# A change to a kernel

A Trainium2 kernel in Tile for eight cores. Each change is traced through the code before it is run; then its result is given, and at the end why.

## The inputs

From the reference program:

~~~python
kernel_name = 'mk_seq_preln_d1_jaxref_r4_0dbe1c'
_drawn_inputs = setup_float32
def setup_float32(seed: int=0):
    np.random.seed(seed)
    _w = jnp.asarray
    def _L0_attn_setup():
        import jax, jax.numpy as jnp
        import numpy as np
        import math
        D_MODEL = 256
        NUM_HEADS = 16
        HEAD = D_MODEL // NUM_HEADS
        EPS = 1e-05
        def _layernorm(x, w, b):
            mean = jnp.mean(x, axis=-1, keepdims=True)
            var = jnp.var(x, axis=-1, keepdims=True)
            return (x - mean) * w / jnp.sqrt(var + EPS) + b
        key = jax.random.key(0)
        ks = jax.random.split(key, 5)
        x = jax.random.normal(ks[0], (2, 512, D_MODEL), dtype=jnp.float32)
        wq = jax.random.uniform(ks[1], (NUM_HEADS, D_MODEL, HEAD), dtype=jnp.float32) * 0.02
        wk = jax.random.uniform(ks[2], (NUM_HEADS, D_MODEL, HEAD), dtype=jnp.float32) * 0.02
        wv = jax.random.uniform(ks[3], (NUM_HEADS, D_MODEL, HEAD), dtype=jnp.float32) * 0.02
        wo = jax.random.uniform(ks[4], (D_MODEL, D_MODEL), dtype=jnp.float32) * 0.02
        ln_w = jnp.ones((D_MODEL,), dtype=jnp.float32)
        ln_b = jnp.zeros((D_MODEL,), dtype=jnp.float32)
        return {'x': x, 'ln_w': ln_w, 'ln_b': ln_b, 'wq': wq, 'wk': wk, 'wv': wv, 'wo': wo}
    _L0_attn_in = _L0_attn_setup()
    def _L0_ffn_setup():
        import jax, jax.numpy as jnp
        import numpy as np
        B, T, E, C, H, G = (2, 512, 8, 256, 512, 16)
        key = jax.random.key(0)
        ks = jax.random.split(key, 7)
        return {'hidden_states': jax.random.normal(ks[0], (B, T, C), jnp.float32), 'w_red': jax.random.normal(ks[1], (C, G), jnp.float32) * 0.02, 'wg': jax.random.normal(ks[2], (E, G), jnp.float32), 'W1': jax.random.normal(ks[3], (E, C, H), jnp.float32) * 0.02, 'b1': jax.random.normal(ks[4], (E, H), jnp.float32) * 0.02, 'W2': jax.random.normal(ks[5], (E, H, C), jnp.float32) * 0.02, 'b2': jax.random.normal(ks[6], (E, C), jnp.float32) * 0.02}
    _L0_ffn_in = _L0_ffn_setup()
    _d = {'L0_attn_x': _L0_attn_in['x'], 'L0_attn_ln_w': _L0_attn_in['ln_w'], 'L0_attn_ln_b': _L0_attn_in['ln_b'], 'L0_attn_wq': _L0_attn_in['wq'], 'L0_attn_wk': _L0_attn_in['wk'], 'L0_attn_wv': _L0_attn_in['wv'], 'L0_attn_wo': _L0_attn_in['wo'], 'L0_ffn_w_red': _L0_ffn_in['w_red'], 'L0_ffn_wg': _L0_ffn_in['wg'], 'L0_ffn_W1': _L0_ffn_in['W1'], 'L0_ffn_b1': _L0_ffn_in['b1'], 'L0_ffn_W2': _L0_ffn_in['W2'], 'L0_ffn_b2': _L0_ffn_in['b2']}
    _x0 = _d['L0_attn_x']
    _d['L0_attn_x'] = jax.random.normal(jax.random.fold_in(jax.random.key(0), 1), (8, 1024, 256), dtype=_x0.dtype)
    del _x0
    return _d
def setup_float32(seed=0):
    import zlib
    import numpy as np
    out = dict(_drawn_inputs(seed))
    spreads = {'L0_attn_ln_w': (1.0, 0.6), 'L0_attn_ln_b': (0.0, 0.404)}
    factors = {'L0_attn_wq': 8.0,
     'L0_attn_wk': 8.0,
     'L0_attn_wv': 8.0,
     'L0_attn_wo': 8.0,
     'L0_ffn_w_red': 7.83,
     'L0_ffn_wg': 7.818,
     'L0_ffn_W1': 7.767,
     'L0_ffn_b1': 64.0,
     'L0_ffn_W2': 7.547,
     'L0_ffn_b2': 200.0}
    for name, (base, spread) in spreads.items():
        noise = np.random.default_rng([zlib.crc32(name.encode()), seed]).standard_normal(out[name].shape)
        drawn = base * np.exp(spread * noise) if base else spread * noise
        out[name] = jnp.asarray(drawn.astype(out[name].dtype))
    for name, factor in factors.items():
        out[name] = (out[name] * factor).astype(out[name].dtype)
    return out
def setup_inputs():
    return {k: jnp.asarray(v).astype(jnp.bfloat16) for k, v in setup_float32(0).items()}
~~~

## The kernel

This version passes the check below.

~~~python
import ml_dtypes
import numpy as np
from concourse import mybir
F32 = mybir.dt.float32
BF = mybir.dt.bfloat16
U32 = mybir.dt.uint32
I32 = mybir.dt.int32
U16 = mybir.dt.uint16
ACT = mybir.ActivationFunctionType
ALU = mybir.AluOpType
AX = mybir.AxisListType
ENG = mybir.EngineType
NT = 8
SHIFT = 55.0
GROUPS = [[0, 1, 2, 3, 4], [5, 6, 7]]
SENDS = [[0, 1, 2, 3, 4], [5, 6], [7]]
MAGIC = float(0x5F3759DF)
def input_shard_spec():
    return {"L0_attn_x": (("core_a", "core_b", "hbm"), None, None)}
def _consts():
    c = np.zeros((128, 418), np.float32)
    c[:, 0:128] = np.eye(128)
    c[:, 160:192] = 8.0
    c[:, 224:256] = 8.0
    for t in range(128):
        c[t, 256 + (127 - t) // 4] = 16.0 ** ((127 - t) % 4)
    c[0, 288:416] = 1.0
    for p in range(128):
        c[p, 416 + (p // 16) % 2] = 0.25
    return c.astype(ml_dtypes.bfloat16)
def kernel(tc, ins, outs):
    nc = tc.nc
    x = ins["L0_attn_x"]
    out = outs[0]
    ctab = nc.inline_tensor(_consts(), name="ctab")
    with (
        tc.sbuf_pool(name="const", bufs=1) as cp,
        tc.sbuf_pool(name="work", bufs=2) as wp,
        tc.sbuf_pool(name="prob", bufs=16) as pp,
        tc.psum_pool(name="ps_s", bufs=3) as pss,
        tc.psum_pool(name="ps_x", bufs=2) as psx,
        tc.manual_schedule(engines={ENG.PE, ENG.Activation, ENG.SP, ENG.DVE}),
    ):
        nc.scalar.preload_act_table_set("exp_and_others")
        x_sb = cp.tile([128, NT, 256], BF, name="x_sb")
        xr = x[0].rearrange("(i p) c -> p i c", p=128)
        ct = cp.tile([128, 418], BF, name="ct")
        lnw = cp.tile([128, 2], BF, name="lnw")
        lnb = cp.tile([128, 2], BF, name="lnb")
        wq = cp.tile([128, 2, 16, 16], BF, name="wq")
        wk = cp.tile([128, 2, 16, 16], BF, name="wk")
        wv = cp.tile([128, 2, 16, 16], BF, name="wv")
        wo = cp.tile([128, 2, 256], BF, name="wo")
        wred = cp.tile([128, 2, 16], BF, name="wred")
        wg = cp.tile([8, 16], BF, name="wg")
        w1s = cp.tile([128, 4, 4, 512], BF, name="w1s")
        w2s = cp.tile([128, 8, 4, 256], BF, name="w2s")
        b1s = cp.tile([128, 4, 512], BF, name="b1s")
        b2s = cp.tile([128, 4, 256], BF, name="b2s")
        ident, base8, cst, e1 = ct[:, 0:128], ct[:, 128:256], ct[:, 256:288], ct[:, 288:416]
        def load_heads(dst, src, kc):
            nc.sync.dma_start(out=dst[:, kc], in_=src[:, kc * 128:kc * 128 + 128, :].rearrange("h c e -> c h e"))
        nc.sync.dma_start(out=x_sb[:, 0:1, :], in_=xr[:, 0:1, :])
        nc.sync.dma_start(out=ct[:], in_=ctab[:, :])
        load_heads(wk, ins["L0_attn_wk"], 0)
        nc.sync.dma_start(out=x_sb[:, 1:4, :], in_=xr[:, 1:4, :])
        load_heads(wk, ins["L0_attn_wk"], 1)
        nc.sync.dma_start(out=lnw[:], in_=ins["L0_attn_ln_w"].rearrange("(k c) -> c k", c=128))
        nc.sync.dma_start(out=lnb[:], in_=ins["L0_attn_ln_b"].rearrange("(k c) -> c k", c=128))
        load_heads(wq, ins["L0_attn_wq"], 0)
        load_heads(wq, ins["L0_attn_wq"], 1)
        load_heads(wv, ins["L0_attn_wv"], 0)
        load_heads(wv, ins["L0_attn_wv"], 1)
        nc.sync.dma_start(out=x_sb[:, 4:8, :], in_=xr[:, 4:8, :])
        nc.sync.dma_start(out=wred[:], in_=ins["L0_ffn_w_red"].rearrange("(k c) g -> c k g", c=128))
        nc.sync.dma_start(out=wg[:], in_=ins["L0_ffn_wg"][:, :])
        nc.sync.dma_start(out=wo[:], in_=ins["L0_attn_wo"].rearrange("(k c) d -> c k d", c=128))
        nc.gpsimd.memset(b1s[:], 0.0)
        for g in range(2):
            nc.sync.dma_start(out=b1s[32 * g:32 * g + 1], in_=ins["L0_ffn_b1"][4 * g:4 * g + 4, :].unsqueeze(0))
        for g in range(4):
            ps = slice(32 * g, 32 * g + 32)
            e0, kk = 4 * (g % 2), g // 2
            for s in range(4):
                r0 = 64 * s + 32 * kk
                nc.sync.dma_start(out=w1s[ps, s], in_=ins["L0_ffn_W1"][e0:e0 + 4, r0:r0 + 32, :].rearrange("e q n -> q e n"))
        nc.gpsimd.memset(b2s[:], 0.0)
        for g in range(2):
            nc.sync.dma_start(out=b2s[32 * g:32 * g + 1], in_=ins["L0_ffn_b2"][4 * g:4 * g + 4, :].unsqueeze(0))
        for g in range(4):
            ps = slice(32 * g, 32 * g + 32)
            e0, kk = 4 * (g % 2), g // 2
            for s in range(8):
                r0 = 64 * s + 32 * kk
                nc.sync.dma_start(out=w2s[ps, s], in_=ins["L0_ffn_W2"][e0:e0 + 4, r0:r0 + 32, :].rearrange("e q n -> q e n"))
        zeros = cp.tile([128, 272], BF, name="zeros")
        nc.vector.memset(zeros[:], 0.0)
        va = cp.tile([128, NT, 16, 17], BF, name="va")
        nc.gpsimd.memset(va[:, :, :, 16:17], 1.0)
        zT = [[cp.tile([128, 2, 128], BF, name=f"zT{a}{b}") for b in range(2)] for a in range(2)]
        gT = [[cp.tile([128, 4, 128], BF, name=f"gT{a}{b}") for b in range(2)] for a in range(2)]
        for a in range(2):
            for b in range(2):
                o = slice(64 - 64 * b, 128 - 64 * b)
                nc.gpsimd.memset(zT[a][b][o], 0.0)
                nc.gpsimd.memset(gT[a][b][o], 0.0)
        st = cp.tile([128, NT, 6], F32, name="st")
        mv = cp.tile([128, NT, 2], F32, name="mv")
        ab = cp.tile([128, 2, NT], F32, name="ab")
        rr = cp.tile([128, 2, NT], F32, name="rr")
        r1p = cp.tile([128, NT], F32, name="r1p")
        m1 = cp.tile([128, NT], F32, name="m1")
        xn = cp.tile([128, NT, 256], BF, name="xn")
        yT = cp.tile([128, 2, NT * 128], BF, name="yT")
        qT = cp.tile([128, 4, NT * 128], BF, name="qT")
        kT = cp.tile([128, 2, NT * 128], BF, name="kT")
        lnwf = cp.tile([128, 2], F32, name="lnwf")
        lnbf = cp.tile([128, 2], F32, name="lnbf")
        msk = cp.tile([128, 2], F32, name="msk")
        ghl = cp.tile([128, 2, 16], BF, name="ghl")
        tags = cp.tile([128, NT, 32], U16, name="tags")
        l8 = cp.tile([128, NT, 8], F32, name="l8")
        score = cp.tile([128, NT], F32, name="score")
        x1 = cp.tile([128, NT, 256], F32, name="x1")
        at = cp.tile([128, NT, 256], BF, name="at")
        hs = cp.tile([128, NT, 512], F32, name="hs")
        gs = cp.tile([128, NT, 512], BF, name="gs")
        res = cp.tile([128, NT, 256], BF, name="res")
        every = [cp.tile([128, 8, len(g), 256], BF, name=f"every{a}") for a, g in enumerate(SENDS)]
        def rsqrt(eng, y, a, t, u):
            eng.tensor_scalar(y.bitcast(I32), a.bitcast(I32), -0.5, MAGIC, ALU.mult, ALU.add)
            for _ in range(3):
                eng.tensor_mul(t, y, y)
                if eng is nc.vector:
                    eng.scalar_tensor_tensor(u, a, -0.5, t, ALU.mult, ALU.mult)
                    eng.scalar_tensor_tensor(y, u, 1.5, y, ALU.add, ALU.mult)
                else:
                    eng.tensor_mul(u, a, t)
                    eng.tensor_scalar(u, u, -0.5, 1.5, ALU.mult, ALU.add)
                    eng.tensor_mul(y, u, y)
        def ln(t0, n, eng):
            ts = slice(t0, t0 + n)
            for i in range(t0, t0 + n):
                nc.vector.bn_stats(st[:, i, :], x_sb[:, i, :])
                nc.vector.bn_aggr(mv[:, i, :], st[:, i, :])
            eng.tensor_scalar_add(ab[:, 0, ts], mv[:, ts, 1], 1e-5)
            eng.tensor_scalar(ab[:, 1, ts], mv[:, ts, 1], 1.0 + 1e-5, 1e-10, ALU.mult, ALU.add)
            t = wp.tile([128, 2, n], F32, name=f"lt{n}")
            u = wp.tile([128, 2, n], F32, name=f"lu{n}")
            rsqrt(eng, rr[:, :, ts], ab[:, :, ts], t[:], u[:])
        def xnorm(i):
            nc.vector.tensor_scalar(xn[:, i, :], x_sb[:, i, :], mv[:, i, 0:1], rr[:, 1, i:i + 1], ALU.subtract, ALU.mult)
        def ln_rest(t0, n):
            yield seg(0, evac=0.41 * n, lat=3.5)
            ln(t0, n, nc.gpsimd)
            base(t0, n)
        def base(t0, n):
            ts = slice(t0, t0 + n)
            nc.gpsimd.tensor_scalar_add(r1p[:, ts], rr[:, 0, ts], 1.0)
            nc.gpsimd.tensor_mul(m1[:, ts], mv[:, ts, 0], rr[:, 0, ts])
            for i in range(t0, t0 + n):
                nc.gpsimd.tensor_scalar(x1[:, i, :], x_sb[:, i, :], r1p[:, i:i + 1], m1[:, i:i + 1], ALU.mult, ALU.subtract)
        use_s = [False]
        def ptile(shape, dt, name):
            if use_s[0]:
                return pss.tile(shape, dt, name=name, tag="s")
            return psx.tile(shape, dt, name=name, tag="x")
        def seg(pe, first=True, evac=None, busy=0.0, lat=0.0, cond=None, total=None):
            return dict(pe=pe, first=first, evac=evac, busy=busy, lat=lat, cond=cond, total=pe if total is None else total)
        def proj(i):
            cs = slice(i * 128, i * 128 + 128)
            yield seg(0.14, evac=0.51, cond=lambda: i in lndone)
            if i > 0:
                xnorm(i)
            tp = ptile([128, 2, 128], BF, "tp")
            for kc in range(2):
                nc.tensor.transpose(tp[:, kc, :], xn[:, i, kc * 128:(kc + 1) * 128], ident)
            for kc in range(2):
                nc.vector.tensor_scalar(yT[:, kc, cs], tp[:, kc, :], lnwf[:, kc:kc + 1], lnbf[:, kc:kc + 1], ALU.mult, ALU.add)
            for w, kind in ((wk, 0), (wq, 1)):
                yield seg(0.28, evac=0.33 if kind == 0 else 0.6)
                p = ptile([128, 2, 128], F32, "pj")
                for c in range(2):
                    for kc in range(2):
                        nc.tensor.matmul(p[:, c, :], w[:, kc, 8 * c:8 * c + 8, :].rearrange("p a b -> p (a b)"), yT[:, kc, cs], start=kc == 0, stop=kc == 1)
                if kind == 0:
                    nc.vector.tensor_copy(kT[:, :, cs], p[:])
                else:
                    nc.vector.tensor_mul(
                        qT[:, :, cs].rearrange("p (c a) t -> p c a t", a=2),
                        p[:].unsqueeze(2).to_broadcast([128, 2, 2, 128]),
                        msk[:].unsqueeze(1).unsqueeze(3).to_broadcast([128, 2, 2, 128]))
            yield seg(0.28, evac=0.33)
            p = ptile([128, 256], F32, "pv")
            for kc in range(2):
                nc.tensor.matmul(p[:], yT[:, kc, cs], wv[:, kc].rearrange("p a b -> p (a b)"), start=kc == 0, stop=kc == 1)
            nc.vector.tensor_copy(va[:, i, :, 0:16], p[:].rearrange("p (h e) -> p h e", h=16))
        def gate_weights():
            yield seg(0, evac=0.1, lat=5.0)
            identf = cp.tile([128, 128], F32, name="identf")
            nc.gpsimd.tensor_copy(identf[:], ident)
            wgf = cp.tile([8, 16], F32, name="wgf")
            wgsq = cp.tile([8, 16], F32, name="wgsq")
            ss = cp.tile([8, 2], F32, name="ss")
            rn = cp.tile([8, 1], F32, name="rn")
            t = cp.tile([8, 1], F32, name="gwt")
            u = cp.tile([8, 1], F32, name="gwu")
            wgn = cp.tile([8, 16], F32, name="wgn")
            wredf = cp.tile([128, 2, 16], F32, name="wredf")
            nc.vector.tensor_copy(wgf[:], wg[:])
            nc.vector.tensor_mul(wgsq[:], wgf[:], wgf[:])
            nc.vector.reduce_sum(ss[:, 0:1], wgsq[:], axis=AX.X)
            nc.gpsimd.tensor_scalar_max(ss[:, 1:2], ss[:, 0:1], 1e-8)
            rsqrt(nc.gpsimd, rn[:], ss[:, 1:2], t[:], u[:])
            nc.gpsimd.tensor_scalar_mul(wgn[:], wgf[:], rn[:])
            nc.gpsimd.tensor_copy(wredf[:], wred[:])
            yield seg(0.6, evac=0.45)
            gps = ptile([16, 512], F32, "gps")
            for kc in range(2):
                nc.tensor.transpose(gps[:, kc * 128:128 + kc * 128], wredf[:, kc, :], identf[:])
            nc.tensor.transpose(gps[:, 256:264], wgn[:], identf[0:8, 0:8])
            wT = cp.tile([16, 264], F32, name="wT")
            nc.vector.tensor_copy(wT[:], gps[:, 0:264])
            yield seg(0.3, evac=0.2)
            gp2 = ptile([128, 2, 8], F32, "gp2")
            for kc in range(2):
                nc.tensor.matmul(gp2[:, kc, :], wT[:, kc * 128:128 + kc * 128], wT[:, 256:264], start=True, stop=True)
            nc.vector.tensor_copy(ghl[:, :, 0:8], gp2[:])
            nc.vector.tensor_sub(ghl[:, :, 8:16], gp2[:], ghl[:, :, 0:8])
            gdone.append(1)
        gdone = []
        lndone = set()
        def divide(i, acc):
            av = acc[:].rearrange("p (h e) -> p h e", e=17)
            rl = wp.tile([128, 16], F32, name="rl")
            nc.vector.reciprocal(rl[:], av[:, :, 16])
            nc.vector.tensor_mul(at[:, i, :].rearrange("p (h e) -> p h e", h=16), av[:, :, 0:16], rl[:].unsqueeze(2).to_broadcast([128, 16, 16]))
        hdone = set()
        odone = set()
        def post(i):
            last = i == NT - 1
            yield seg(0.14, evac=0.2)
            tp = ptile([128, 2, 128], BF, "tpa")
            for kc in range(2):
                nc.tensor.transpose(tp[:, kc, :], at[:, i, kc * 128:(kc + 1) * 128], ident)
            aT = wp.tile([128, 2, 128], BF, name="aT")
            nc.vector.tensor_copy(aT[:], tp[:])
            yield seg(0.28, evac=0.34, busy=0.8 if last else 0.41, lat=0.4 if last else 3.0)
            ow = ptile([128, 256], F32, "ow")
            for kc in range(2):
                nc.tensor.matmul(ow[:], aT[:, kc, :], wo[:, kc, :], start=kc == 0, stop=kc == 1)
            nc.vector.tensor_add(x1[:, i, :], ow[:], x1[:, i, :])
            st2 = wp.tile([128, 6], F32, name="st2")
            mv2 = wp.tile([128, 2], F32, name="mv2")
            nc.vector.bn_stats(st2[:], x1[:, i, :])
            nc.vector.bn_aggr(mv2[:], st2[:])
            rs = wp.tile([128, 4], F32, name="rs")
            eng = nc.vector if last else nc.gpsimd
            eng.tensor_scalar_add(rs[:, 0:1], mv2[:, 1:2], 1e-5)
            rsqrt(eng, rs[:, 1:2], rs[:, 0:1], rs[:, 2:3], rs[:, 3:4])
            yield seg(0, evac=0.33)
            z = wp.tile([128, 256], BF, name="z")
            nc.vector.tensor_scalar(z[:], x1[:, i, :], mv2[:, 0:1], rs[:, 1:2], ALU.subtract, ALU.mult)
            yield seg(0.14, evac=0.4, cond=lambda: i < 2 or i - 2 in hdone)
            ze, zo = zT[i % 2]
            tp2 = ptile([128, 2, 128], BF, "tpz")
            for kc in range(2):
                nc.tensor.transpose(tp2[:, kc, :], z[:, kc * 128:(kc + 1) * 128], ident)
            nc.vector.tensor_copy(ze[0:64], tp2[0:64])
            nc.vector.tensor_copy(zo[64:128], tp2[64:128])
            yield seg(0.11, evac=0.15, busy=0.5, lat=0.2, cond=lambda: len(gdone) > 0)
            lg = ptile([128, 16], F32, "lg")
            for kc in range(2):
                for b, zz in enumerate((ze, zo)):
                    nc.tensor.matmul(lg[:], zz[:, kc, :], ghl[:, kc, :], start=kc + b == 0, stop=kc + b == 2)
            lo = wp.tile([128, 8], F32, name="lo")
            nc.vector.tensor_copy(lo[:], lg[:, 8:16])
            nc.vector.tensor_add(l8[:, i], lg[:, 0:8], lo[:])
            mx = wp.tile([128, 8], F32, name="mx")
            ix = wp.tile([128, 8], U32, name="ix")
            nc.vector.max_with_indices(mx[:], ix[:], l8[:, i])
            tb = wp.tile([128, 128], BF, name="tb")
            ixf = wp.tile([128, 1], F32, name="ixf")
            nc.vector.tensor_copy(ixf[:], ix[:, 0:1])
            nc.vector.tensor_scalar(tb[:], base8, ixf[:], None, ALU.add)
            nc.vector.tensor_scalar(l8[:, i], l8[:, i], mx[:, 0:1], None, ALU.subtract)
            yield seg(0.03, evac=0.1)
            tg = ptile([128, 32], F32, "tg")
            nc.tensor.matmul(tg[:], tb[:], cst, start=True, stop=True)
            nc.vector.tensor_copy(tags[:, i, :], tg[:])
            yield seg(0.55, total=1.4)
            h = ptile([128, 512], F32, "h")
            nc.tensor.matmul_sparse(h[:], e1, tags[:, i, :], b1s[:], start=True, stop=False)
            nc.tensor.matmul_sparse(h[:], ze[:, 0, :], tags[:, i, :], w1s[:, 0], start=False, stop=False)
            yield seg(0.55, first=False)
            nc.tensor.matmul_sparse(h[:], zo[:, 0, :], tags[:, i, :], w1s[:, 1], start=False, stop=False)
            nc.tensor.matmul_sparse(h[:], ze[:, 1, :], tags[:, i, :], w1s[:, 2], start=False, stop=False)
            yield seg(0.28, first=False, evac=0.6)
            nc.tensor.matmul_sparse(h[:], zo[:, 1, :], tags[:, i, :], w1s[:, 3], start=False, stop=True)
            if last:
                for hf in range(2):
                    nc.scalar.activation(gs[:, i, hf * 256:hf * 256 + 256], h[:, hf * 256:hf * 256 + 256], ACT.Gelu)
            else:
                nc.vector.tensor_copy(hs[:, i, :], h[:])
            hdone.add(i)
            if last:
                scores([i], True)
                push(second(i))
        def scores(grp, use_tanh):
            t0, n = grp[0], len(grp)
            ts = slice(t0, t0 + n)
            e = wp.tile([128, n, 8], F32, name=f"e{n}")
            se = wp.tile([128, n], F32, name=f"se{n}")
            if not use_tanh:
                nc.scalar.activation(e[:], l8[:, ts], ACT.Exp)
                nc.vector.reduce_sum(se[:], e[:], axis=AX.X)
            else:
                nc.scalar.activation(e[:], l8[:, ts], ACT.Tanh, scale=0.5)
                nc.vector.tensor_scalar(e[:], e[:], -1.0, 1.0, ALU.mult, ALU.add)
                nc.vector.reciprocal(e[:], e[:])
                nc.vector.reduce_sum(se[:], e[:], axis=AX.X)
                nc.vector.tensor_scalar(se[:], se[:], 2.0, -8.0, ALU.mult, ALU.add)
            nc.vector.reciprocal(score[:, ts], se[:])
        def gelu_group(gi):
            todo = GROUPS[gi] if gi == 0 else GROUPS[gi][:-1]
            t0, n = todo[0], len(todo)
            if gi == 0:
                scores(todo, False)
            nc.scalar.preload_act_table_set("gelu_and_others")
            T["act"] = max(T["act"], T["pe"]) + 1.4
            for i in todo:
                nc.scalar.activation(gs[:, i, :], hs[:, i, :], ACT.Gelu)
                T["act"] += 0.48
                push(second(i), T["act"] + 0.2)
            if gi == 1:
                scores(todo, True)
            if gi == 0:
                nc.scalar.preload_act_table_set("exp_and_others")
                T["act"] += 1.3
        def second(i):
            yield seg(0.28, evac=0.67, cond=lambda: i < 2 or i - 2 in odone)
            ge, go = gT[i % 2]
            tp = ptile([128, 4, 128], BF, "tpg")
            for s in range(4):
                nc.tensor.transpose(tp[:, s, :], gs[:, i, s * 128:(s + 1) * 128], ident)
            nc.vector.tensor_copy(ge[0:64], tp[0:64])
            nc.vector.tensor_copy(go[64:128], tp[64:128])
            yield seg(0.42, total=1.3)
            o = ptile([128, 256], F32, "o")
            nc.tensor.matmul_sparse(o[:], e1, tags[:, i, :], b2s[:], start=True, stop=False)
            for s in range(8):
                nc.tensor.matmul_sparse(o[:], gT[i % 2][s % 2][:, s // 2, :], tags[:, i, :], w2s[:, s], start=False, stop=s == 7)
                if s == 1 or s == 4:
                    yield seg(0.42, first=False, evac=None if s == 1 else 0.4)
            nc.vector.scalar_tensor_tensor(res[:, i, :], o[:], score[:, i:i + 1], x1[:, i, :], ALU.mult, ALU.add)
            odone.add(i)
            for gi, grp in enumerate(SENDS):
                if grp[-1] == i:
                    send(gi)
        def send(gi):
            grp = SENDS[gi]
            t0, n = grp[0], len(grp)
            ev = every[gi]
            with tc.collective(replica_groups=[list(range(8))], shared_outs=[ev[:]], sems=1) as cc:
                (recv,) = cc.sems
                cc.remote_dma_broadcast_einops(
                    ev[:].rearrange("p r a c -> p r (a c)"), res[:, t0:t0 + n].rearrange("p a c -> p (a c)"), remote_sem=recv, repeat="R p f -> S p R f")
                cc.wait_inc(recv, 16, acquire=[ev[:]])
            for r in range(8):
                nc.sync.dma_start(out=out[r, t0 * 128:(t0 + n) * 128, :].rearrange("(a p) c -> p a c", p=128), in_=ev[:, r])
        T = dict(pe=0.0, act=0.0, dve=0.0, pool=0.0)
        x_free = [0.0, 0.0]
        s_free = [0.0, 0.0, 0.0]
        queue = []
        SEM = 0.2
        class Item:
            pass
        def advance(e):
            try:
                e.desc = next(e.gen)
            except StopIteration:
                if e in queue:
                    queue.remove(e)
                e.desc = None
        def push(gen, ready=0.0, front=False):
            e = Item()
            e.gen, e.ready, e.bank = gen, ready, None
            if front:
                queue.insert(0, e)
            else:
                queue.append(e)
            e.desc = None
            advance(e)
            return e
        def options(e, allow_s):
            d = e.desc
            if d["cond"] is not None and not d["cond"]():
                return None
            if d["pe"] == 0:
                return max(e.ready - 0.2, 0.0), None
            if not d["first"]:
                return e.ready, e.bank
            m = 0 if x_free[0] <= x_free[1] else 1
            k = min(range(3), key=lambda a: s_free[a])
            if not allow_s or x_free[m] <= max(T["pe"], e.ready) or x_free[m] <= s_free[k]:
                return max(e.ready, x_free[m]), ("x", m)
            return max(e.ready, s_free[k]), ("s", k)
        def set_free(bank, t):
            (x_free if bank[0] == "x" else s_free)[bank[1]] = t
        def emit(e, start, bank):
            d = e.desc
            if d["pe"] > 0:
                e.bank = bank
                use_s[0] = bank[0] == "s"
                T["pe"] = max(T["pe"], start) + d["pe"]
                done = T["pe"]
            else:
                done = max(start, 0.0)
            if d["evac"] is not None:
                s0 = max(T["dve"], done + (SEM if d["pe"] > 0 else 0.0))
                T["dve"] = s0 + d["evac"] + d["busy"]
                if d["pe"] > 0:
                    set_free(bank, s0 + d["evac"] + SEM)
                e.ready = s0 + d["evac"] + d["busy"] + d["lat"] + SEM
            else:
                e.ready = done
                set_free(bank, 1e9)
            advance(e)
        def finish(e):
            while e.desc is not None:
                o = options(e, True)
                if o is None:
                    for f in list(queue):
                        if f.desc["pe"] == 0 and options(f, True) is not None:
                            emit(f, *options(f, True))
                    o = options(e, True)
                emit(e, *o)
            return e.ready
        def fill_once(limit, allow_s):
            best = None
            for e in list(queue):
                o = options(e, allow_s)
                if o is None:
                    continue
                start, bank = o
                d = e.desc
                if d["pe"] == 0:
                    if start <= T["dve"] + 0.1 and start <= T["pe"] + 0.5:
                        emit(e, start, None)
                        return True
                    continue
                end = max(T["pe"], start) + d["pe"]
                if end > limit:
                    continue
                if bank[0] == "s" and d["first"]:
                    if d["evac"] is None or max(T["dve"], end + SEM) + d["evac"] + SEM > limit:
                        continue
                if start <= T["pe"] + 0.02:
                    emit(e, start, bank)
                    return True
                if best is None or start < best[1]:
                    best = (e, start, bank)
            if best is not None:
                return best
            return False
        warm = pss.tile([128, 512], F32, name="warm", tag="s")
        for _ in range(14):
            nc.tensor.matmul(warm[:, 0:272], zeros[:, 0:128], zeros[:], start=True, stop=True)
        ln(0, 1, nc.vector)
        xnorm(0)
        nc.vector.tensor_copy(lnwf[:], lnw[:])
        nc.vector.tensor_copy(lnbf[:], lnb[:])
        nc.vector.tensor_copy(msk[:], ct[:, 416:418])
        lndone.update(range(4))
        use_s[0] = True
        p0 = proj(0)
        next(p0)
        next(p0)
        ln(1, 3, nc.vector)
        for _ in p0:
            pass
        use_s[0] = False
        base(0, 4)
        def mark(t0, n):
            yield from ln_rest(t0, n)
            for i in range(t0, t0 + n):
                lndone.add(i)
        T["pe"] = T["dve"] = 0.0
        projs = {1: push(proj(1)), 2: push(proj(2))}
        push(mark(4, 4))
        push(gate_weights())
        units = []
        for i in range(NT):
            order = [i] + list(range(i))
            for n, tb in enumerate(order):
                units.append((i, tb, n == 0, n == len(order) - 1))
        accs = {}
        pend = []
        def qk(u):
            i, tb, first, last = units[u]
            sps = [pss.tile([128, 2, 4, 128], F32, name=f"sp{pr}", tag="s") for pr in range(2)]
            for j in range(4):
                for g in range(4):
                    gr = slice(32 * g, 32 * g + 32)
                    nc.tensor.matmul(sps[g // 2][:, g % 2, j, :], kT[gr, j // 2, tb * 128:(tb + 1) * 128], qT[gr, j, i * 128:(i + 1) * 128], start=True, stop=True)
            return sps
        burst = [None]
        def pv_wanted():
            if not pend:
                return False
            i = pend[0][0]
            if burst[0] is not None or len(pend) >= 6:
                return True
            mine = [a for a in pend if a[0] == i]
            return any(a[3] for a in mine) or (i == NT - 1 and len(mine) >= 4)
        def pv_start():
            if burst[0] is None:
                return max(pend[0][4], min(x_free))
            return pend[0][4]
        def pv():
            i, tb, Ps, last, ready = pend.pop(0)
            T["pe"] = max(T["pe"], ready)
            if i not in accs:
                acc = psx.tile([128, 272], F32, name="acc", tag="x")
                nc.tensor.matmul(acc[:], zeros[:, 0:128], zeros[:], start=True, stop=False, skip_group_check=True)
                accs[i] = acc
                m = 0 if x_free[0] <= x_free[1] else 1
                T["pe"] = max(T["pe"], x_free[m]) + 0.15
                x_free[m] = 1e9
                burst[0] = m
            acc = accs[i]
            for pr in range(2):
                for gi in range(2):
                    for j in range(4):
                        hh = 8 * (j // 2) + 2 * (2 * pr + gi) + j % 2
                        nc.tensor.matmul(acc[:, hh * 17:hh * 17 + 17], Ps[pr][:, gi, j, :], va[:, tb, hh, :], start=False, stop=last, skip_group_check=True)
            T["pe"] += 0.44
            if last:
                divide(i, acc)
                T["dve"] = max(T["dve"], T["pe"] + SEM) + 0.55
                x_free[burst[0]] = T["dve"] + SEM
                burst[0] = None
                push(post(i), T["dve"] + SEM)
        def until(t_qk, slack, allow_s):
            while True:
                if pv_wanted() and pv_start() <= T["pe"] + 0.05 and T["pe"] + 0.45 <= t_qk + slack:
                    pv()
                    continue
                r = fill_once(t_qk + slack, allow_s)
                if r is True:
                    continue
                nxt = t_qk
                if pv_wanted():
                    nxt = min(nxt, pv_start())
                if r is not False:
                    nxt = min(nxt, r[1])
                if nxt >= t_qk or T["pe"] >= t_qk:
                    break
                T["pe"] = max(T["pe"] + 0.01, nxt)
        nxt = qk(0)
        T["pe"] = 0.5
        ends = [0.0, 0.0]
        order3 = [0, 1, 2]
        gelu0 = False
        for u, (i, tb, first, last) in enumerate(units):
            sps = nxt
            if not gelu0 and set(GROUPS[0]) <= hdone and T["dve"] <= T["act"] + 0.5:
                gelu_group(0)
                gelu0 = True
            Ps = []
            T["act"] = max(T["act"], T["pe"] + SEM)
            ready = 0.0
            slots = order3[:2]
            for pr in range(2):
                P = pp.tile([128, 2, 4, 128], BF, name="P")
                nc.scalar.activation(P[:], sps[pr][:], ACT.Exp, bias=-SHIFT)
                T["act"] += 0.905
                ready = T["act"] + SEM
                s_free[slots[pr]] = T["act"] + SEM
                if tb == i:
                    Pf = P[:].rearrange("p a b c -> p (a b c)")
                    nc.gpsimd.affine_select(Pf, Pf, pattern=[[0, 8], [1, 128]], compare_op=ALU.is_ge, fill=0.0, base=0, channel_multiplier=-1)
                    T["pool"] = max(T["pool"], T["act"] + SEM) + 1.04
                    ready = T["pool"] + SEM
                Ps.append(P)
            pend.append((i, tb, Ps, last, ready))
            pend.sort(key=lambda a: (a[0], a[3], a[4]))
            if first:
                if i == 0:
                    projs[3] = push(proj(3))
                elif i + 3 < NT:
                    projs[i + 3] = push(proj(i + 3), front=True)
            if u + 1 < len(units):
                if last:
                    tq = finish(projs[i + 1])
                    T["pe"] = max(T["pe"], tq)
                sf = sorted(s_free)
                t_qk = sf[1]
                while len(pend) > 6:
                    pv()
                until(t_qk, 0.3, True)
                sf = sorted(range(3), key=lambda a: s_free[a])
                T["pe"] = max(T["pe"], s_free[sf[1]])
                order3 = sf
                nxt = qk(u + 1)
                for a in sf[:2]:
                    s_free[a] = 1e9
                T["pe"] += 0.5
        while pend:
            pv()
        flag = [False]
        while queue or not flag[0]:
            if not gelu0 and set(GROUPS[0]) <= hdone:
                gelu_group(0)
                gelu0 = True
            if not flag[0] and gelu0 and {5, 6} <= hdone:
                gelu_group(1)
                flag[0] = True
                continue
            r = fill_once(1e8, False)
            if r is True:
                continue
            assert r is not False or any(e.desc["pe"] == 0 for e in queue)
            if r is False:
                T["pe"] += 0.1
                T["dve"] = max(T["dve"], T["pe"])
            else:
                T["pe"] = max(T["pe"] + 0.01, r[1])
                T["dve"] = max(T["dve"], T["pe"] - 0.2)
~~~

## The check

Each version is built for the chip and then run in the instruction-level simulator with its race detector on. The run must end, and the outputs must be finite and agree with the reference within bounds. A version can fail by a data race, a semaphore race, a deadlock, NaN or inf, wrong values, a read of memory that it has not written, or a refusal by the build. The simulator fills memory that was never written with NaN and refuses most reads of bytes that still belong to an earlier tile. Tile gives a tile its slot at its first write; tiles of one tag take their slots in the order in which the code first writes them, while other ready work may be reordered; a deadlock over slots is found when the kernel is built.

## Change 1, to the kernel above

~~~diff
--- before.py
+++ after.py
@@ -35,13 +35,13 @@
     ctab = nc.inline_tensor(_consts(), name="ctab")
     with (
         tc.sbuf_pool(name="const", bufs=1) as cp,
-        tc.sbuf_pool(name="work", bufs=2) as wp,
+        tc.sbuf_pool(name="work", bufs=5) as wp,
         tc.sbuf_pool(name="prob", bufs=16) as pp,
         tc.psum_pool(name="ps_s", bufs=3) as pss,
         tc.psum_pool(name="ps_x", bufs=2) as psx,
         tc.manual_schedule(engines={ENG.PE, ENG.Activation, ENG.SP, ENG.DVE}),
     ):
-        nc.scalar.preload_act_table_set("exp_and_others")
+        nc.scalar.preload_act_table_set("natural_log_exp_and_others")
         x_sb = cp.tile([128, NT, 256], BF, name="x_sb")
         xr = x[0].rearrange("(i p) c -> p i c", p=128)
         ct = cp.tile([128, 418], BF, name="ct")
@@ -60,15 +60,15 @@
         ident, base8, cst, e1 = ct[:, 0:128], ct[:, 128:256], ct[:, 256:288], ct[:, 288:416]
         def load_heads(dst, src, kc):
             nc.sync.dma_start(out=dst[:, kc], in_=src[:, kc * 128:kc * 128 + 128, :].rearrange("h c e -> c h e"))
-        nc.sync.dma_start(out=x_sb[:, 0:1, :], in_=xr[:, 0:1, :])
+        nc.sync.dma_start(out=x_sb[:, 0:2, :], in_=xr[:, 0:2, :])
         nc.sync.dma_start(out=ct[:], in_=ctab[:, :])
         load_heads(wk, ins["L0_attn_wk"], 0)
-        nc.sync.dma_start(out=x_sb[:, 1:4, :], in_=xr[:, 1:4, :])
         load_heads(wk, ins["L0_attn_wk"], 1)
         nc.sync.dma_start(out=lnw[:], in_=ins["L0_attn_ln_w"].rearrange("(k c) -> c k", c=128))
         nc.sync.dma_start(out=lnb[:], in_=ins["L0_attn_ln_b"].rearrange("(k c) -> c k", c=128))
         load_heads(wq, ins["L0_attn_wq"], 0)
         load_heads(wq, ins["L0_attn_wq"], 1)
+        nc.sync.dma_start(out=x_sb[:, 2:4, :], in_=xr[:, 2:4, :])
         load_heads(wv, ins["L0_attn_wv"], 0)
         load_heads(wv, ins["L0_attn_wv"], 1)
         nc.sync.dma_start(out=x_sb[:, 4:8, :], in_=xr[:, 4:8, :])
@@ -127,33 +127,27 @@
         gs = cp.tile([128, NT, 512], BF, name="gs")
         res = cp.tile([128, NT, 256], BF, name="res")
         every = [cp.tile([128, 8, len(g), 256], BF, name=f"every{a}") for a, g in enumerate(SENDS)]
-        def rsqrt(eng, y, a, t, u):
-            eng.tensor_scalar(y.bitcast(I32), a.bitcast(I32), -0.5, MAGIC, ALU.mult, ALU.add)
+        def rsqrt_pool(y, a, v, eps_, u):
+            nc.gpsimd.tensor_scalar(a, v, -0.5, -0.5 * eps_, ALU.mult, ALU.add)
+            nc.gpsimd.tensor_scalar(y.bitcast(I32), a.bitcast(I32), -0.5, MAGIC - 2.0 ** 30 - 2.0 ** 22, ALU.mult, ALU.add)
             for _ in range(3):
-                eng.tensor_mul(t, y, y)
-                if eng is nc.vector:
-                    eng.scalar_tensor_tensor(u, a, -0.5, t, ALU.mult, ALU.mult)
-                    eng.scalar_tensor_tensor(y, u, 1.5, y, ALU.add, ALU.mult)
-                else:
-                    eng.tensor_mul(u, a, t)
-                    eng.tensor_scalar(u, u, -0.5, 1.5, ALU.mult, ALU.add)
-                    eng.tensor_mul(y, u, y)
-        def ln(t0, n, eng):
+                nc.gpsimd.tensor_scalar(u, y, a, y, ALU.mult, ALU.mult)
+                nc.gpsimd.tensor_scalar(y, u, 1.5, y, ALU.add, ALU.mult)
+        def rsqrt_act(y, a):
+            nc.scalar.activation(y, a, ACT.Ln)
+            nc.scalar.activation(y, y, ACT.Exp, scale=-0.5)
+        def stats(t0, n):
             ts = slice(t0, t0 + n)
             for i in range(t0, t0 + n):
                 nc.vector.bn_stats(st[:, i, :], x_sb[:, i, :])
+            for i in range(t0, t0 + n):
                 nc.vector.bn_aggr(mv[:, i, :], st[:, i, :])
-            eng.tensor_scalar_add(ab[:, 0, ts], mv[:, ts, 1], 1e-5)
-            eng.tensor_scalar(ab[:, 1, ts], mv[:, ts, 1], 1.0 + 1e-5, 1e-10, ALU.mult, ALU.add)
-            t = wp.tile([128, 2, n], F32, name=f"lt{n}")
-            u = wp.tile([128, 2, n], F32, name=f"lu{n}")
-            rsqrt(eng, rr[:, :, ts], ab[:, :, ts], t[:], u[:])
+            nc.vector.tensor_scalar_add(ab[:, 0, ts], mv[:, ts, 1], 1e-5)
+            nc.vector.tensor_scalar(ab[:, 1, ts], mv[:, ts, 1], 1.0 + 1e-5, 1e-10, ALU.mult, ALU.add)
+        def inv(t0, n):
+            rsqrt_act(rr[:, :, t0:t0 + n], ab[:, :, t0:t0 + n])
         def xnorm(i):
             nc.vector.tensor_scalar(xn[:, i, :], x_sb[:, i, :], mv[:, i, 0:1], rr[:, 1, i:i + 1], ALU.subtract, ALU.mult)
-        def ln_rest(t0, n):
-            yield seg(0, evac=0.41 * n, lat=3.5)
-            ln(t0, n, nc.gpsimd)
-            base(t0, n)
         def base(t0, n):
             ts = slice(t0, t0 + n)
             nc.gpsimd.tensor_scalar_add(r1p[:, ts], rr[:, 0, ts], 1.0)
@@ -211,7 +205,7 @@
             nc.vector.tensor_mul(wgsq[:], wgf[:], wgf[:])
             nc.vector.reduce_sum(ss[:, 0:1], wgsq[:], axis=AX.X)
             nc.gpsimd.tensor_scalar_max(ss[:, 1:2], ss[:, 0:1], 1e-8)
-            rsqrt(nc.gpsimd, rn[:], ss[:, 1:2], t[:], u[:])
+            rsqrt_pool(rn[:], t[:], ss[:, 1:2], 0.0, u[:])
             nc.gpsimd.tensor_scalar_mul(wgn[:], wgf[:], rn[:])
             nc.gpsimd.tensor_copy(wredf[:], wred[:])
             yield seg(0.6, evac=0.45)
@@ -245,7 +239,7 @@
                 nc.tensor.transpose(tp[:, kc, :], at[:, i, kc * 128:(kc + 1) * 128], ident)
             aT = wp.tile([128, 2, 128], BF, name="aT")
             nc.vector.tensor_copy(aT[:], tp[:])
-            yield seg(0.28, evac=0.34, busy=0.8 if last else 0.41, lat=0.4 if last else 3.0)
+            yield seg(0.28, evac=0.34, busy=0.55, lat=0.9 if last else 2.2)
             ow = ptile([128, 256], F32, "ow")
             for kc in range(2):
                 nc.tensor.matmul(ow[:], aT[:, kc, :], wo[:, kc, :], start=kc == 0, stop=kc == 1)
@@ -255,9 +249,11 @@
             nc.vector.bn_stats(st2[:], x1[:, i, :])
             nc.vector.bn_aggr(mv2[:], st2[:])
             rs = wp.tile([128, 4], F32, name="rs")
-            eng = nc.vector if last else nc.gpsimd
-            eng.tensor_scalar_add(rs[:, 0:1], mv2[:, 1:2], 1e-5)
-            rsqrt(eng, rs[:, 1:2], rs[:, 0:1], rs[:, 2:3], rs[:, 3:4])
+            if last:
+                nc.vector.tensor_scalar_add(rs[:, 0:1], mv2[:, 1:2], 1e-5)
+                rsqrt_act(rs[:, 1:2], rs[:, 0:1])
+            else:
+                rsqrt_pool(rs[:, 1:2], rs[:, 0:1], mv2[:, 1:2], 1e-5, rs[:, 2:3])
             yield seg(0, evac=0.33)
             z = wp.tile([128, 256], BF, name="z")
             nc.vector.tensor_scalar(z[:], x1[:, i, :], mv2[:, 0:1], rs[:, 1:2], ALU.subtract, ALU.mult)
@@ -335,7 +331,7 @@
             if gi == 1:
                 scores(todo, True)
             if gi == 0:
-                nc.scalar.preload_act_table_set("exp_and_others")
+                nc.scalar.preload_act_table_set("natural_log_exp_and_others")
                 T["act"] += 1.3
         def second(i):
             yield seg(0.28, evac=0.67, cond=lambda: i < 2 or i - 2 in odone)
@@ -466,29 +462,35 @@
         warm = pss.tile([128, 512], F32, name="warm", tag="s")
         for _ in range(14):
             nc.tensor.matmul(warm[:, 0:272], zeros[:, 0:128], zeros[:], start=True, stop=True)
-        ln(0, 1, nc.vector)
+        stats(0, 2)
+        inv(0, 2)
         xnorm(0)
         nc.vector.tensor_copy(lnwf[:], lnw[:])
         nc.vector.tensor_copy(lnbf[:], lnb[:])
         nc.vector.tensor_copy(msk[:], ct[:, 416:418])
-        lndone.update(range(4))
+        lndone.update(range(2))
         use_s[0] = True
         p0 = proj(0)
         next(p0)
         next(p0)
-        ln(1, 3, nc.vector)
-        for _ in p0:
-            pass
+        next(p0)
+        d0 = next(p0)
         use_s[0] = False
-        base(0, 4)
         def mark(t0, n):
-            yield from ln_rest(t0, n)
-            for i in range(t0, t0 + n):
-                lndone.add(i)
+            yield seg(0, evac=0.41 * n + 0.3, lat=0.5)
+            stats(t0, n)
+            yield seg(0, evac=0.05, lat=0.4)
+            inv(t0, n)
+            lndone.update(range(t0, t0 + n))
         T["pe"] = T["dve"] = 0.0
-        projs = {1: push(proj(1)), 2: push(proj(2))}
+        projs = {1: push(proj(1))}
+        push(mark(2, 2))
+        projs[2] = push(proj(2))
         push(mark(4, 4))
         push(gate_weights())
+        e0 = Item()
+        e0.gen, e0.ready, e0.bank, e0.desc = p0, 0.0, None, d0
+        queue.insert(0, e0)
         units = []
         for i in range(NT):
             order = [i] + list(range(i))
@@ -583,6 +585,8 @@
                     T["pool"] = max(T["pool"], T["act"] + SEM) + 1.04
                     ready = T["pool"] + SEM
                 Ps.append(P)
+            if first:
+                base(i, 1)
             pend.append((i, tb, Ps, last, ready))
             pend.sort(key=lambda a: (a[0], a[3], a[4]))
             if first:
~~~

### Trace

1. The hunks, in order.
 - `wp` goes from 2 to 5 slots per tag. The preloaded ACT set becomes `natural_log_exp_and_others`, here and at the end of `gelu_group(0)`.
 - The `x_sb` DMAs are re-split 0:2, 2:4, 4:8.
 - `rsqrt` becomes `rsqrt_pool` (GpSimd) and `rsqrt_act` (Ln, then Exp with scale -0.5). `ln`/`ln_rest` become `stats`/`inv`, and `lt`/`lu` go.
 - `gate_weights` and `post` call the new functions; the model's `busy`/`lat` numbers change.
 - The prologue stops `p0` after four `next` calls and queues the rest as `e0`. `mark` runs for blocks 2..3 and 4..7.
 - `base(i, 1)` moves into the unit loop.

2. Space. The `wp` tags are small: `aT` and `z` 512 B, `tb` 256 B, the rest tens of bytes. Three more slots of each add about 5 KB. The large tiles (`every` 32768, `P` 16 x 2048, `w1s`, `w2s` and `hs` 16384 each, and the others) bring the total to roughly 198 KB. The limit is about 208 KiB, so it fits.

3. Is the seed in `rsqrt_pool` right when `a` is negative? With a = -0.5x, its bits as int32 are I_x - 2^23 - 2^31. Times -0.5 this gives -0.5 I_x + 2^22 + 2^30. The constant `MAGIC - 2.0 ** 30 - 2.0 ** 22` removes exactly the surplus. The steps u = y·a·y and y = (u + 1.5)·y are Newton's. All operands are one column wide, so `a` and `y` serve as [P,1] scalars of one dtype, and no PSUM is touched by GpSimd. This closes.

4. Are Ln and Exp served by one set? The Trainium skill's page on ScalarE activation LUTs says that `natural_log_exp_and_others` holds both exp and ln, and that a load is placed before any activation needing one. The inputs are var + 1e-5 and var·(1 + 1e-5) + 1e-10, both positive for these rows. Closed by the two `ab` lines in `stats`.

5. DMA split and statistics. `stats(0, 2)` reads blocks 0..1, which the first DMA writes. Blocks 2..3 are read by `mark(2, 2)`, traced after their DMA. `lndone.update(range(t0, t0 + n))` follows `inv`, so `proj(2)` cannot run `xnorm(2)` before `rr` is written. `base(1, 1)` needs `rr` of block 1, which `inv(0, 2)` wrote. These have their writers.

6. What did `p0` leave unfinished? In `proj(0)` the yields are: before `tp`; before the k projection; before the q projection; before the v projection. The first `next` stops at yield one. The second runs `tp` and `yT`, the third `kT[0]`, the fourth `qT[0]` and stops at the v descriptor, `d0`. The removed lines `for _ in p0: pass` were what ran `nc.vector.tensor_copy(va[:, i, :, 0:16], ...)` for i = 0. That write now happens only when something calls `emit(e0, ...)`. The only other writer of `va` is the memset of column 16:17.

7. Who reads `va[:, 0, :, 0:16]`? The matmuls in `pv()`: `va[:, tb, hh, :]`, with tb = 0 for unit 0. Question: is `e0` emitted before the first `pv()`? `pv()` tests no condition on it, and `finish` is called on `projs[i + 1]`, never on `e0`. The model times must decide, so they are run.

8. Unit 0, (0, 0, True, True). After `qk(0)`, T pe = 0.5.
 - ACT: start 0.7, then 1.605 and 2.51; `s_free` = [1.805, 2.71, 0].
 - Pool select: 2.845 then 3.885; the pending `ready` = 4.085.
 - `finish(projs[1])` runs because `last` holds. Segment 1: pe 0.64, dve 1.35, x_free[0] = 1.55, ready 1.55. Segment 2: pe 1.83, dve 2.36, x_free[1] = 2.56. Segment 3: pe 2.84, dve 3.64, x_free[0] = 3.84. Segment 4: pe 4.12, dve 4.65, x_free[1] = 4.85. So T pe = 4.85. Its condition (1 in `lndone`) holds, so the branch for waiting items is not taken.
 - `t_qk` = 1.805. In `until(1.805, 0.3)`, `pv` needs 4.85 + 0.45 <= 2.105: no. In `fill_once`, `e0` would end at 4.85 + 0.28 = 5.13 > 2.105: skipped. Only items with pe = 0 are emitted (`mark(2, 2)`, `mark(4, 4)` and `gate_weights` first segments). Then the loop breaks.
 - `qk(1)` follows; T pe = 5.35. `e0` is still in the queue.

9. Unit 1, (1, 1, True, False).
 - ACT: 5.55, 6.455, 7.36; `s_free` = [7.56, 2.71, 6.655], hence `t_qk` = 6.655.
 - `proj(4)` is pushed to the front. `last` is False, so `finish` is not called.
 - `until(6.655, 0.3)` tests `pv` before `fill_once`. `pv_wanted()`: pend[0] has i = 0 with `last` True, so True. `pv_start()` = max(4.085, 3.84) = 4.085 <= 5.40. And 5.35 + 0.45 = 5.80 <= 6.955. All three hold, so `pv()` is called at once.
 - Its 16 matmuls read `va[:, 0, hh, 0:17]`, of which columns 0..15 have no write yet in the code. The copy that fills them is traced later. Tile orders a later write after this read, so dependency tracking cannot rescue the value.

10. Does any slack in those numbers undo this? The deciding margins are 5.13 against 2.105, and 5.80 against 6.955, both wide. The times are Python constants, fixed at trace time and independent of the chip's schedule. PE and DVE are under `manual_schedule`, with this code's order.

11. Remaining places. `hs`, the sends and the collective are unchanged. The last `post` uses `rsqrt_act` on ACT, where Ln and Exp are again in one set or reloaded. Nothing there is met earlier than step 9.

12. Weighing. The read in step 9 is certain on every run: the probability-times-value matmuls of block 0 consume 16 of each 17 columns from bytes of `va` that nothing has written. The simulator fills such memory with NaN, but the primary fault is the read of unwritten memory. The forecast is a failure by a read before the first write.

Verdict before the run: it reads memory that it has not written, or goes out of bounds (chance of passing: 4 in 100).

### Result

The version read memory that it had not written, or went out of bounds.

~~~text
concourse.bass_interp.WorkerFailure: Worker process crashed during simulation: 1 (exit code 1), 2 (exit code 1), 3 (exit code 1), 4 (exit code 1), 5 (exit code 1), 6 (exit code 1), 7 (exit code 1), 8 (exit code 1)
Worker 1 raised RuntimeError: Attempt to read data for sbuf tensor va_197 (id: 21) accessed memory that's partially uninitialized
(The other workers' errors are in this exception's `raised`, and on stderr.)
~~~

## Trying a fix

Step 9 found this fault. Tensor `va_197` in the message is the tile `va`, and "partially uninitialized" fits its memset column 16 beside the unwritten columns 0..15 of block 0. All eight workers fail alike. A repair must emit `e0` before the first `pv()`.

~~~diff
--- before.py
+++ after.py
@@ -597,4 +597,5 @@
             if u + 1 < len(units):
                 if last:
+                    finish(e0)
                     tq = finish(projs[i + 1])
                     T["pe"] = max(T["pe"], tq)
~~~

Unit 0 has `last` True, so `finish(e0)` traces the V copy of block 0 before any `pv()`; afterwards its `desc` is None and the call does nothing. `e0` takes a free x bank at 0.5. `T["pe"]` becomes 5.82 after `qk(1)`, and the second segment of `mark(2, 2)` still comes before `finish(projs[2])`. The new order could meet a slot deadlock, or a numeric fault hidden so far could show; both look unlikely. Chance of passing: 87 in 100.

The patched version passed the check.

The run confirms that forcing `e0` first removes the read; the patched version was not run on a chip. "All eight workers fail alike" goes too far: the message prints only worker 1's error and exit codes for the rest. The patch cures the fault. It gives up the filler freedom of `e0`, now ahead of `proj(1)`'s segments and `qk(1)`. Draining `p0` in the prologue would also mend it, but undoes the deferral. No run tested a hunk alone.

## Why change 1 failed

The rule is from the code: a copy traced after its reader cannot feed it, since a dependency only makes the later write wait. The kernel before the change was protected by `for _ in p0: pass`, which drained `p0` before any `pv()`. A chip would be harmed too, by the code: it would multiply by whatever bytes were there (not run).

The trace in hindsight. The forecast was right, for the right cause. Step 9 decided it, resting on steps 6 to 8: its recounted times (4.085, 5.40, 5.80, 6.955) hold, as do 4.85 and 5.13 in step 8.

Two statements are false. Step 2 calls the rest of the `wp` tags "tens of bytes", but `e5`, [128, 5, 8] in F32, is 160 B; the total still fits. Step 6: "The only other writer of `va` is the memset of column 16:17"; `proj(1)` to `proj(7)` also copy into columns 0..15, of blocks 1 to 7. For block 0, the one read, the claim holds.

The result settles the question of step 7, whether `e0` runs before the first `pv()`: it does not. That the version was built and reached the simulator bears out step 2, that the tiles fit. The failed run does not by itself confirm steps 3 to 5, but the patched version keeps those edits and passed the check.

To carry over. When a prologue generator that was drained on the spot becomes a queued item, list each buffer its remaining segments write and check that those writes are traced before every reader that needs them, because the item is forced first or the reader is held back by a condition; here the list scheduler's time model alone decided, and the reader came first.
